# A change to a kernel

A Trainium2 kernel in Tile for eight cores. Each change is traced through the code before it is run; then its result is given, and at the end why.

## The inputs

From the reference program:

~~~python
kernel_name = 'mk_macaron_d1_jaxref_r8_1ba0fc'
_drawn_inputs = setup_float32
def setup_float32(seed: int=0):
    np.random.seed(seed)
    _w = jnp.asarray
    def _L0_attn_setup():
        import jax, jax.numpy as jnp
        import numpy as np
        DIM = 128
        HEADS = 16
        DIM_HEAD = 64
        INNER = HEADS * DIM_HEAD
        EPS = 1e-10
        def safe_softmax(s):
            m = jnp.max(s, axis=-1, keepdims=True)
            e = jnp.exp(s - m)
            return e / (jnp.sum(e, axis=-1, keepdims=True) + EPS)
        key = jax.random.key(0)
        ks = jax.random.split(key, 6)
        B, N = (4, 256)
        x = jax.random.normal(ks[0], (B, N, DIM), dtype=jnp.float32)
        s_in = 1.0 / np.sqrt(DIM)
        s_inner = 1.0 / np.sqrt(INNER)
        Wq = jax.random.uniform(ks[1], (INNER, DIM), jnp.float32, -s_in, s_in)
        Wk = jax.random.uniform(ks[2], (INNER, DIM), jnp.float32, -s_in, s_in)
        Wv = jax.random.uniform(ks[3], (INNER, DIM), jnp.float32, -s_in, s_in)
        Wo = jax.random.uniform(ks[4], (DIM, INNER), jnp.float32, -s_inner, s_inner)
        bo = jax.random.uniform(ks[5], (DIM,), jnp.float32, -s_inner, s_inner)
        return {'x': x, 'Wq': Wq, 'Wk': Wk, 'Wv': Wv, 'Wo': Wo, 'bo': bo}
    _L0_attn_in = _L0_attn_setup()
    def _L0_ffn_setup():
        import jax, jax.numpy as jnp
        import numpy as np
        TOP_K = 8
        key = jax.random.key(0)
        k0, k1, k2, k3, k4 = jax.random.split(key, 5)
        B, S, D, E, F = (4, 256, 128, 64, 96)
        scale = 0.02
        return {'hidden_states': jax.random.normal(k0, (B, S, D), dtype=jnp.float32), 'gate_w': jax.random.normal(k1, (E, D), dtype=jnp.float32) * scale, 'gate_proj': jax.random.normal(k2, (E, D, F), dtype=jnp.float32) * scale, 'up_proj': jax.random.normal(k3, (E, D, F), dtype=jnp.float32) * scale, 'down_proj': jax.random.normal(k4, (E, F, D), dtype=jnp.float32) * scale}
    _L0_ffn_in = _L0_ffn_setup()
    _d = {'L0_attn_x': _L0_attn_in['x'], 'L0_attn_Wq': _L0_attn_in['Wq'], 'L0_attn_Wk': _L0_attn_in['Wk'], 'L0_attn_Wv': _L0_attn_in['Wv'], 'L0_attn_Wo': _L0_attn_in['Wo'], 'L0_attn_bo': _L0_attn_in['bo'], 'L0_ffn_gate_w': _L0_ffn_in['gate_w'], 'L0_ffn_gate_proj': _L0_ffn_in['gate_proj'], 'L0_ffn_up_proj': _L0_ffn_in['up_proj'], 'L0_ffn_down_proj': _L0_ffn_in['down_proj']}
    _x0 = _d['L0_attn_x']
    _d['L0_attn_x'] = jax.random.normal(jax.random.fold_in(jax.random.key(0), 1), (16, 256, 128), dtype=_x0.dtype)
    del _x0
    return _d
def setup_float32(seed=0):
    import zlib
    import numpy as np
    out = dict(_drawn_inputs(seed))
    spreads = {}
    factors = {'L0_attn_Wq': 4.633,
     'L0_attn_Wk': 4.598,
     'L0_attn_bo': 2.804,
     'L0_ffn_gate_w': 8.0,
     'L0_ffn_gate_proj': 8.0,
     'L0_ffn_up_proj': 8.0,
     'L0_ffn_down_proj': 8.0}
    for name, (base, spread) in spreads.items():
        noise = np.random.default_rng([zlib.crc32(name.encode()), seed]).standard_normal(out[name].shape)
        drawn = base * np.exp(spread * noise) if base else spread * noise
        out[name] = jnp.asarray(drawn.astype(out[name].dtype))
    for name, factor in factors.items():
        out[name] = (out[name] * factor).astype(out[name].dtype)
    return out
def setup_inputs():
    return {k: jnp.asarray(v).astype(jnp.bfloat16) for k, v in setup_float32(0).items()}
~~~

## The kernel

This version passes the check below.

~~~python
from concourse import mybir
import concourse.bass as bass
from concourse.masks import make_identity
ACT = mybir.ActivationFunctionType
ALU = mybir.AluOpType
AX = mybir.AxisListType
ET = mybir.EngineType
BF = mybir.dt.bfloat16
F32 = mybir.dt.float32
PSUM = bass.MemoryType.PSUM
NCORES = 8
E, F, D = 64, 96, 128
NJ, NC3 = 16, 3
LN_EPS = 1e-5
SM_EPS = 1e-10
def input_shard_spec():
    return {"L0_attn_x": (("core_a", "core_b", "hbm"), None, None)}
def nosync(tc, later, earlier):
    tc.add_manual_dep(
        later.ins, earlier.ins.name,
        mybir.DependencyInfo(mybir.DependencyClass.NoSync, mybir.DependencyReason.DATA),
        reason="order",
    )
def kernel(tc, ins, outs):
    nc = tc.nc
    out = outs[0][:, :, :]
    ins = {k: v[tuple(slice(None) for _ in v.shape)] for k, v in ins.items()}
    x_in = ins["L0_attn_x"]
    wg_in = ins["L0_ffn_gate_proj"]
    wu_in = ins["L0_ffn_up_proj"]
    wd_in = ins["L0_ffn_down_proj"]
    with (
        tc.sbuf_pool(name="const", bufs=1) as cp,
        tc.sbuf_pool(name="work", bufs=2) as wp,
        tc.tile_pool(name="psA", bufs=6, space=PSUM) as psA,
        tc.tile_pool(name="psY", bufs=2, space=PSUM) as psY,
    ):
        sp_last = [None]
        def spdma(out, in_):
            i = nc.sync.dma_start(out=out, in_=in_)
            if sp_last[0] is not None:
                nosync(tc, i, sp_last[0])
            sp_last[0] = i
            return i
        xb = cp.tile([128, 2, 2, D], BF, name="xb")
        for b in range(2):
            spdma(xb[:, b], x_in[b].rearrange("(p c) d -> p c d", c=2))
        gwn = cp.tile([E, D], BF, name="gwn")
        spdma(gwn[:], ins["L0_ffn_gate_w"][:, :])
        wg = cp.tile([128, E * F], BF, name="wg")
        wu = cp.tile([128, E * F], BF, name="wu")
        wd = cp.tile([128, NJ, NC3 * D], BF, name="wd")
        wd_v = wd_in.rearrange("e f d -> (e f d)").rearrange("(j p q) -> p j q", p=128, q=NC3 * D)
        def load_gu(e0, e1):
            for w, src in ((wg, wg_in), (wu, wu_in)):
                spdma(w[:, e0 * F:e1 * F].rearrange("p (e f) -> p e f", f=F),
                      src[e0:e1].rearrange("e d f -> d e f"))
        def load_d(j0, j1):
            spdma(wd[:, j0:j1], wd_v[:, j0:j1])
        load_gu(0, 4)
        load_gu(4, 12)
        load_gu(12, 24)
        load_d(0, 5)
        id32 = cp.tile([128, 128], F32, name="id32")
        make_identity(nc, id32[:])
        idb = cp.tile([128, 128], BF, name="idb")
        nc.vector.tensor_copy(idb[:], id32[:])
        mhalf = cp.tile([128, 1], F32, name="mhalf")
        nc.vector.memset(mhalf[:], -0.5)
        ones1 = cp.tile([1, 128], BF, name="ones1")
        nc.vector.memset(ones1[:], 1.0)
        vones = [cp.tile([128, 2, 16, 65], BF, name=f"v{b}") for b in range(2)]
        gwT = cp.tile([128, E], F32, name="gwT")
        def prep_gate():
            pg = psA.tile([128, E], BF, name="pg", tag="a")
            nc.tensor.transpose(pg[:], gwn[:], idb[:E, :E])
            nc.vector.tensor_copy(gwT[:], pg[:])
        def layernorm(x, xh):
            st = wp.tile([128, 2, 6], F32, name="st")
            mv = wp.tile([128, 2, 2], F32, name="mv")
            for c in range(2):
                nc.vector.bn_stats(st[:, c], x[:, c])
            for c in range(2):
                nc.vector.bn_aggr(mv[:, c], st[:, c])
            ve = wp.tile([128, 2], F32, name="ve")
            nc.vector.tensor_scalar(ve[:], mv[:, :, 1], LN_EPS, None, ALU.add)
            rs = wp.tile([128, 2], F32, name="rs")
            nc.gpsimd.tensor_tensor(out=rs[:], in0=ve[:], in1=mhalf[:].to_broadcast([128, 2]), op=ALU.pow)
            for c in range(2):
                nc.vector.tensor_scalar(xh[:, c], x[:, c], mv[:, c, 0:1], rs[:, c:c + 1], ALU.subtract, ALU.mult)
        def route_x(x, xT):
            xh = wp.tile([128, 2, D], F32, name="xh32")
            layernorm(x, xh)
            pt = psA.tile([128, 2, 128], F32, name="pt", tag="a")
            for c in range(2):
                nc.tensor.transpose(pt[:, c], xh[:, c], id32[:])
            xT32 = wp.tile([128, 2, 128], F32, name="xT32")
            nc.scalar.copy(xT, pt[:].rearrange("p c t -> p (c t)"))
            nc.vector.tensor_copy(xT32[:], pt[:])
            return xT32
        def route_w(xT32, tagn, wb):
            pl = psA.tile([128, 2, E], F32, name="pl", tag="a")
            for c in range(2):
                nc.tensor.matmul(pl[:, c], lhsT=xT32[:, c], rhs=gwT[:], start=True, stop=True)
            lg = wp.tile([128, 2, E], F32, name="lg")
            nc.vector.tensor_copy(lg[:], pl[:])
            m8 = wp.tile([128, 2, 8], F32, name="m8")
            lr = wp.tile([128, 2, E], F32, name="lr")
            nm = wp.tile([128, 2], F32, name="nm")
            th = wp.tile([128, 2, E], F32, name="th")
            ee = wp.tile([128, 2, E], F32, name="ee")
            for c in range(2):
                nc.vector.max(m8[:, c], lg[:, c])
            nc.vector.tensor_scalar(nm[:], m8[:, :, 0], -0.5, None, ALU.mult)
            for c in range(2):
                nc.scalar.activation(th[:, c], lg[:, c], ACT.Tanh, bias=nm[:, c:c + 1], scale=0.5)
                nc.vector.match_replace(lr[:, c], m8[:, c], lg[:, c], -3.0e38)
            nc.vector.tensor_tensor(out=lr[:], in0=lr[:], in1=lg[:], op=ALU.not_equal)
            nc.vector.scalar_tensor_tensor(ee[:], th[:], 1.0, lr[:], ALU.add, ALU.mult)
            nc.vector.tensor_scalar(th[:], th[:], -1.0, 1.0, ALU.mult, ALU.add)
            nc.vector.reciprocal(th[:], th[:])
            nc.vector.tensor_tensor(out=ee[:], in0=ee[:], in1=th[:], op=ALU.mult)
            sm = wp.tile([128, 2], F32, name="sm")
            nc.vector.tensor_reduce(out=sm[:], in_=ee[:], axis=AX.X, op=ALU.add)
            nc.vector.reciprocal(sm[:], sm[:])
            cw = wp.tile([128, 2, E], BF, name="cw")
            for c in range(2):
                nc.vector.tensor_scalar(cw[:, c], ee[:, c], sm[:, c:c + 1], 0.5, ALU.mult, ALU.mult)
            pc = psA.tile([E, 2, 128], BF, name="pc", tag="a")
            for c in range(2):
                nc.tensor.transpose(pc[:, c], cw[:, c], idb[:])
            cwT = wp.tile([E, 256], BF, name="cwT")
            nc.vector.tensor_copy(cwT[:], pc[:].rearrange("e c t -> e (c t)"))
            dr = nc.dram_tensor(f"cw_{tagn}", [E, 256], BF)
            spdma(dr[:, :], cwT[:])
            for i in range(4):
                spdma(wb[32 * i:32 * i + 32], dr[i::4, :].unsqueeze(0).to_broadcast([32, NJ, 256]))
        wgv = wg[:].rearrange("p (j i c) -> p j c i", c=NC3, i=128)
        wuv = wu[:].rearrange("p (j i c) -> p j c i", c=NC3, i=128)
        def gu(unit, xT, n):
            j, b = unit
            su = wp.tile([128, 6, 256], BF, name="su", bufs=8)
            insts = []
            for m in range(3):
                g = psA.tile([128, 512], F32, name="g", tag="a")
                u = psA.tile([128, 512], F32, name="u", tag="a")
                for w, p in ((wgv, g), (wuv, u)):
                    if b is None:
                        nc.tensor.matmul(p[:], lhsT=w[:, j, m], rhs=xT[:], start=True, stop=True)
                    else:
                        for k in range(2):
                            q = 2 * m + k
                            nc.tensor.matmul(p[:, 256 * k:256 * k + 256], lhsT=w[:, 2 * j + q // 3, q % 3],
                                             rhs=xT[:, 256 * b:256 * b + 256], start=True, stop=True)
                s = wp.tile([128, 512], BF, name="s", bufs=4)
                insts.append(nc.scalar.activation(s[:], g[:], ACT.Silu))
                so = su[:, 2 * m:2 * m + 2].rearrange("p k t -> p (k t)")
                if m == 2:
                    ub = wp.tile([128, 512], BF, name="ub", bufs=3)
                    nc.scalar.copy(ub[:], u[:])
                    nc.vector.tensor_mul(so, s[:], ub[:])
                else:
                    nc.vector.tensor_mul(so, s[:], u[:])
            return su, insts
        def hd(unit, su, wb, y, n, last=False):
            j, b = unit
            for i in range(2):
                if b is None:
                    jj, bb, sv = j, i, su[:, i::2]
                else:
                    jj, bb, sv = 2 * j + i, b, su[:, 3 * i:3 * i + 3]
                h = wp.tile([128, 3, 256], BF, name="h", bufs=6)
                pool = (i == 0 or n % 4 == 0) and not last
                eng = nc.gpsimd if pool else nc.vector
                eng.tensor_mul(h[:], sv, wb[:, bb, jj].unsqueeze(1).to_broadcast([128, 3, 256]))
                for c3 in range(NC3):
                    for t in range(2):
                        nc.tensor.matmul(
                            y[bb][:, t], lhsT=h[:, c3, 128 * t:128 * t + 128],
                            rhs=wd[:, jj, c3 * D:c3 * D + D],
                            start=(jj == 0 and c3 == 0 and t == 0),
                            stop=(jj == NJ - 1 and c3 == NC3 - 1), skip_group_check=True)
        wnat, wT = {}, {}
        def load_attn_weights():
            for n in ("q", "k", "v"):
                wnat[n] = cp.tile([128, 8, D], BF, name=f"wn{n}")
                spdma(wnat[n][:], ins[f"L0_attn_W{n}"].rearrange("(a p) d -> p a d", p=128))
            wnat["o"] = cp.tile([128, 8, D], BF, name="wno")
            spdma(wnat["o"][:], ins["L0_attn_Wo"].rearrange("p (a d) -> p a d", d=D))
            bo2 = cp.tile([1, 2, D], BF, name="bo2")
            for c in range(2):
                spdma(bo2[:, c], ins["L0_attn_bo"].unsqueeze(0))
            return bo2
        def prep_attn_weight(n):
            wT[n] = cp.tile([128, 8, D], BF, name=f"wT{n}")
            p = psA.tile([128, 8, D], BF, name="pw", tag="a")
            for a in range(8):
                nc.tensor.transpose(p[:, a], wnat[n][:, a], idb[:])
            if n == "q":
                nc.scalar.mul(wT[n][:], p[:], 0.125)
            else:
                nc.scalar.copy(wT[n][:], p[:])
        lsv = cp.tile([128, 2, 8, 4], F32, name="lsv")
        class Attn:
            def __init__(self, b, x):
                self.b, self.x = b, x
                self.qk, self.pe, self.o = {}, {}, {}
                self.exps = []
            def pre(self):
                b = self.b
                xh = wp.tile([128, 2, D], BF, name="xhb")
                layernorm(self.x, xh)
                pt = psA.tile([128, 2, 128], BF, name="pta", tag="a")
                for c in range(2):
                    nc.tensor.transpose(pt[:, c], xh[:, c], idb[:])
                self.xT = wp.tile([128, 256], BF, name="xTa")
                nc.vector.tensor_copy(self.xT[:], pt[:].rearrange("p c t -> p (c t)"))
                self.v = vones[b]
            def vproj(self, c, hf):
                pv = psA.tile([128, 8, 64], F32, name="pv", tag="a")
                nc.tensor.matmul(pv[:].rearrange("p h d -> p (h d)"), lhsT=self.xT[:, 128 * c:128 * c + 128],
                                 rhs=wT["v"][:, 4 * hf:4 * hf + 4].rearrange("p a d -> p (a d)"),
                                 start=True, stop=True)
                nc.scalar.copy(self.v[:, c, 8 * hf:8 * hf + 8, 0:64], pv[:])
            def bias(self):
                self.po = psY.tile([128, 2, D], F32, name="po", tag="y")
                nc.tensor.matmul(self.po[:].rearrange("p c d -> p (c d)"), lhsT=ones1[:],
                                 rhs=bo2[:].rearrange("p c d -> p (c d)"),
                                 start=True, stop=False, skip_group_check=True)
            def proj(self, hp):
                pqk = psA.tile([128, 2, 256], F32, name="pqk", tag="a")
                nc.tensor.matmul(pqk[:, 0], lhsT=wT["q"][:, hp], rhs=self.xT[:], start=True, stop=True)
                nc.tensor.matmul(pqk[:, 1], lhsT=wT["k"][:, hp], rhs=self.xT[:], start=True, stop=True)
                qk = wp.tile([128, 2, 256], BF, name="qk", bufs=12)
                nc.vector.tensor_copy(qk[:], pqk[:])
                self.qk[hp] = qk
            def scores(self, hp):
                qk = self.qk.pop(hp)
                ss = [psA.tile([128, 2, 256], F32, name=f"s{h}", tag="a") for h in "ab"]
                for kc in range(2):
                    for hh, s in enumerate(ss):
                        r = slice(64 * hh, 64 * hh + 64)
                        nc.tensor.matmul(s[:, kc], lhsT=qk[r, 1, 128 * kc:128 * kc + 128], rhs=qk[r, 0],
                                         start=True, stop=True)
                pe = wp.tile([128, 2, 2, 256], BF, name="pe", bufs=4)
                for hh, s in enumerate(ss):
                    self.exps.append(nc.scalar.activation(pe[:, hh], s[:], ACT.Exp))
                self.pe[hp] = pe
            def av(self, hp):
                pe = self.pe.pop(hp)
                pav = psA.tile([128, 2, 2, 65], F32, name="pav", tag="a")
                for hh in range(2):
                    for qc in range(2):
                        for kc in range(2):
                            nc.tensor.matmul(pav[:, qc, hh], lhsT=pe[:, hh, kc, 128 * qc:128 * qc + 128],
                                             rhs=self.v[:, kc, 2 * hp + hh], start=(kc == 0), stop=(kc == 1))
                ls = lsv[:, self.b, hp].rearrange("p (q h) -> p q h", q=2).unsqueeze(3)
                nc.vector.tensor_scalar(ls, pav[:, :, :, 64:65], SM_EPS, None, ALU.add)
                o = wp.tile([128, 2, 2, 64], BF, name="o", bufs=4)
                nc.vector.reciprocal(ls, ls)
                nc.vector.tensor_mul(o[:], pav[:, :, :, 0:64], ls.to_broadcast([128, 2, 2, 64]))
                self.o[hp] = o
            def outp(self, hp):
                o = self.o.pop(hp)
                pot = psA.tile([128, 2, 128], BF, name="pot", tag="a")
                for qc in range(2):
                    nc.tensor.transpose(pot[:, qc], o[:, qc].rearrange("p h d -> p (h d)"), idb[:])
                oT = wp.tile([128, 2, 128], BF, name="oT", bufs=4)
                nc.scalar.copy(oT[:], pot[:])
                for qc in range(2):
                    nc.tensor.matmul(self.po[:, qc], lhsT=oT[:, qc], rhs=wT["o"][:, hp],
                                     start=False, stop=(hp == 7), skip_group_check=True)
        x1 = cp.tile([128, 2, 2, D], F32, name="x1")
        x2 = cp.tile([128, 2, 2, D], F32, name="x2")
        x3 = cp.tile([128, 2, 2, D], BF, name="x3")
        every = cp.tile([128, 8, 2 * 2 * D], BF, name="every")
        xTs = [cp.tile([128, 512], BF, name=f"xT{i}") for i in range(2)]
        wbs = [cp.tile([128, 2, NJ, 256], BF, name=f"wb{i}") for i in range(2)]
        t32 = [route_x(xb[:, b], xTs[0][:, 256 * b:256 * b + 256]) for b in range(2)]
        prep_gate()
        for b in range(2):
            route_w(t32[b], f"a{b}", wbs[0][:, b])
        load_gu(24, 36)
        load_gu(36, 48)
        load_d(5, 12)
        load_gu(48, 64)
        load_d(12, 16)
        bo2 = load_attn_weights()
        for b in range(2):
            nc.gpsimd.memset(vones[b][:, :, :, 64:65], 1.0)
        y = [psY.tile([128, 2, D], F32, name="y", tag="y") for _ in range(2)]
        units = [(j, None) for j in range(8)] + [(j, 0) for j in range(4, 8)] + [(j, 1) for j in range(4, 8)]
        LAG = 3
        sus, silus = {}, []
        att = [Attn(b, x1[:, b]) for b in range(2)]
        extra = {11: lambda: prep_attn_weight("q"), 12: lambda: prep_attn_weight("k"),
                 13: lambda: prep_attn_weight("v")}
        for n in range(len(units) + LAG):
            if n < len(units):
                sus[n], si = gu(units[n], xTs[0], n)
                silus += si
            if n >= LAG:
                hd(units[n - LAG], sus.pop(n - LAG), wbs[0], y, n, last=(n - LAG in (11, 14, 15)))
            if n in extra:
                extra[n]()
            if n - LAG == 11:
                nc.vector.tensor_add(x1[:, 0], y[0][:], xb[:, 0])
                att[0].pre()
            if n - LAG == 12:
                for c in range(2):
                    for hf in range(2):
                        att[0].vproj(c, hf)
                for hp in range(4):
                    att[0].proj(hp)
        nc.vector.tensor_add(x1[:, 1], y[1][:], xb[:, 1])
        prep_attn_weight("o")
        att[0].bias()
        seq = [(b, hp) for b in range(2) for hp in range(8)]
        xr = {}
        todo = [lambda hp=hp: att[0].proj(hp) for hp in range(4, 8)]
        def v1():
            for c in range(2):
                for hf in range(2):
                    att[1].vproj(c, hf)
        todo2 = [v1] + [lambda hp=hp: att[1].proj(hp) for hp in range(8)]
        def finish(b):
            nc.vector.tensor_add(x2[:, b], att[b].po[:], x1[:, b])
            t = route_x(x2[:, b], xTs[1][:, 256 * b:256 * b + 256])
            route_w(t, f"b{b}", wbs[1][:, b])
        for i in range(len(seq) + 2):
            if i < len(seq):
                b, hp = seq[i]
                att[b].scores(hp)
            if i == 1:
                att[1].pre()
                att[1].bias()
            if todo:
                todo.pop(0)()
            if i >= 2:
                for _ in range(2):
                    if todo2:
                        todo2.pop(0)()
            if 1 <= i <= len(seq):
                b, hp = seq[i - 1]
                att[b].av(hp)
            if i >= 2:
                b, hp = seq[i - 2]
                att[b].outp(hp)
                if hp == 7:
                    finish(b)
        for b in range(2):
            for e in att[b].exps:
                nosync(tc, e, silus[-1])
        exps = att[0].exps + att[1].exps
        y = [psY.tile([128, 2, D], F32, name="y", tag="y") for _ in range(2)]
        units = [(j, b) for b in range(2) for j in range(8)]
        LAG = 3
        for n in range(len(units) + LAG):
            if n < len(units):
                sus[n], si = gu(units[n], xTs[1], n)
                for s in si:
                    nosync(tc, s, exps[-1])
            if n >= LAG:
                hd(units[n - LAG], sus.pop(n - LAG), wbs[1], y, n, last=(n - LAG in (7, 14, 15)))
            if n - LAG in (7, 15):
                b = (n - LAG) // 8
                nc.vector.tensor_add(x3[:, b], y[b][:], x2[:, b])
        x3f = x3[:].rearrange("p b c d -> p (b c d)")
        with tc.collective(replica_groups=[list(range(8))], shared_outs=[every[:]], sems=1) as cc:
            (recv,) = cc.sems
            cc.remote_dma_broadcast_einops(every[:], x3f, remote_sem=recv, repeat="R p f -> S p R f")
            cc.wait_inc(recv, 16, acquire=[every[:]])
        ov = out.rearrange("(r b) (p c) d -> b p r c d", b=2, c=2)
        ev = every[:].rearrange("p r (b c d) -> b p r c d", b=2, c=2)
        for b in range(2):
            spdma(ov[b], ev[b])
~~~

## The check

Each version is built for the chip and then run in the instruction-level simulator with its race detector on. The run must end, and the outputs must be finite and agree with the reference within bounds. A version can fail by a data race, a semaphore race, a deadlock, NaN or inf, wrong values, a read of memory that it has not written, or a refusal by the build. The simulator fills memory that was never written with NaN and refuses most reads of bytes that still belong to an earlier tile. Tile gives a tile its slot at its first write; tiles of one tag take their slots in the order in which the code first writes them, while other ready work may be reordered; a deadlock over slots is found when the kernel is built.

## Change 1, to the kernel above

~~~diff
--- before.py
+++ after.py
@@ -15,12 +15,6 @@
 SM_EPS = 1e-10
 def input_shard_spec():
     return {"L0_attn_x": (("core_a", "core_b", "hbm"), None, None)}
-def nosync(tc, later, earlier):
-    tc.add_manual_dep(
-        later.ins, earlier.ins.name,
-        mybir.DependencyInfo(mybir.DependencyClass.NoSync, mybir.DependencyReason.DATA),
-        reason="order",
-    )
 def kernel(tc, ins, outs):
     nc = tc.nc
     out = outs[0][:, :, :]
@@ -34,14 +28,10 @@
         tc.sbuf_pool(name="work", bufs=2) as wp,
         tc.tile_pool(name="psA", bufs=6, space=PSUM) as psA,
         tc.tile_pool(name="psY", bufs=2, space=PSUM) as psY,
+        tc.manual_schedule(),
     ):
-        sp_last = [None]
         def spdma(out, in_):
-            i = nc.sync.dma_start(out=out, in_=in_)
-            if sp_last[0] is not None:
-                nosync(tc, i, sp_last[0])
-            sp_last[0] = i
-            return i
+            return nc.sync.dma_start(out=out, in_=in_)
         xb = cp.tile([128, 2, 2, D], BF, name="xb")
         for b in range(2):
             spdma(xb[:, b], x_in[b].rearrange("(p c) d -> p c d", c=2))
@@ -60,126 +50,169 @@
         load_gu(0, 4)
         load_gu(4, 12)
         load_gu(12, 24)
-        load_d(0, 5)
+        load_gu(24, 32)
+        load_d(0, 8)
+        warm = cp.tile([128, 1], F32, name="warm")
+        nc.vector.memset(warm[:], 0.0)
+        nc.scalar.activation(warm[:], warm[:], ACT.Silu)
         id32 = cp.tile([128, 128], F32, name="id32")
         make_identity(nc, id32[:])
         idb = cp.tile([128, 128], BF, name="idb")
-        nc.vector.tensor_copy(idb[:], id32[:])
+        nc.scalar.copy(idb[:], id32[:])
         mhalf = cp.tile([128, 1], F32, name="mhalf")
         nc.vector.memset(mhalf[:], -0.5)
         ones1 = cp.tile([1, 128], BF, name="ones1")
         nc.vector.memset(ones1[:], 1.0)
-        vones = [cp.tile([128, 2, 16, 65], BF, name=f"v{b}") for b in range(2)]
+        vt = [cp.tile([128, 2, 16, 65], BF, name=f"v{b}") for b in range(2)]
+        for b in range(2):
+            nc.gpsimd.memset(vt[b][:, :, :, 64:65], 1.0)
         gwT = cp.tile([128, E], F32, name="gwT")
-        def prep_gate():
-            pg = psA.tile([128, E], BF, name="pg", tag="a")
-            nc.tensor.transpose(pg[:], gwn[:], idb[:E, :E])
-            nc.vector.tensor_copy(gwT[:], pg[:])
-        def layernorm(x, xh):
-            st = wp.tile([128, 2, 6], F32, name="st")
-            mv = wp.tile([128, 2, 2], F32, name="mv")
-            for c in range(2):
+        def flat(ap):
+            return ap.rearrange("p a t -> p (a t)")
+        def layernorm(x, xh, C):
+            st = wp.tile([128, C, 6], F32, name=f"st{C}")
+            mv = wp.tile([128, C, 2], F32, name=f"mv{C}")
+            for c in range(C):
                 nc.vector.bn_stats(st[:, c], x[:, c])
-            for c in range(2):
+            for c in range(C):
                 nc.vector.bn_aggr(mv[:, c], st[:, c])
-            ve = wp.tile([128, 2], F32, name="ve")
-            nc.vector.tensor_scalar(ve[:], mv[:, :, 1], LN_EPS, None, ALU.add)
-            rs = wp.tile([128, 2], F32, name="rs")
-            nc.gpsimd.tensor_tensor(out=rs[:], in0=ve[:], in1=mhalf[:].to_broadcast([128, 2]), op=ALU.pow)
-            for c in range(2):
+            yield
+            rs = wp.tile([128, C], F32, name=f"rs{C}")
+            nc.vector.tensor_scalar(rs[:], mv[:, :, 1], LN_EPS, None, ALU.add)
+            for k in range(0, C, 2):
+                nc.gpsimd.tensor_tensor(out=rs[:, k:k + 2], in0=rs[:, k:k + 2], in1=mhalf[:].to_broadcast([128, 2]),
+                                        op=ALU.pow)
+            yield
+            for c in range(C):
                 nc.vector.tensor_scalar(xh[:, c], x[:, c], mv[:, c, 0:1], rs[:, c:c + 1], ALU.subtract, ALU.mult)
-        def route_x(x, xT):
-            xh = wp.tile([128, 2, D], F32, name="xh32")
-            layernorm(x, xh)
-            pt = psA.tile([128, 2, 128], F32, name="pt", tag="a")
-            for c in range(2):
-                nc.tensor.transpose(pt[:, c], xh[:, c], id32[:])
-            xT32 = wp.tile([128, 2, 128], F32, name="xT32")
-            nc.scalar.copy(xT, pt[:].rearrange("p c t -> p (c t)"))
-            nc.vector.tensor_copy(xT32[:], pt[:])
-            return xT32
-        def route_w(xT32, tagn, wb):
-            pl = psA.tile([128, 2, E], F32, name="pl", tag="a")
-            for c in range(2):
+        def route_x(x, xT, C, box):
+            xh = wp.tile([128, C, D], F32, name=f"xh{C}")
+            yield from layernorm(x, xh, C)
+            yield
+            xT32 = wp.tile([128, C, 128], F32, name=f"xT32{C}")
+            for k in range(0, C, 2):
+                pt = psA.tile([128, 2, 128], F32, name="pt", tag="a")
+                for c in range(2):
+                    nc.tensor.transpose(pt[:, c], xh[:, k + c], id32[:])
+                nc.scalar.copy(xT[:, 128 * k:128 * k + 256], flat(pt[:]))
+                nc.vector.tensor_copy(xT32[:, k:k + 2], pt[:])
+            box.append(xT32)
+        def route_w(xT32, C, tagn, wb_aps, exp=False):
+            pl = psA.tile([128, C, E], F32, name="pl", tag="a")
+            for c in range(C):
                 nc.tensor.matmul(pl[:, c], lhsT=xT32[:, c], rhs=gwT[:], start=True, stop=True)
-            lg = wp.tile([128, 2, E], F32, name="lg")
+            lg = wp.tile([128, C, E], F32, name=f"lg{C}")
             nc.vector.tensor_copy(lg[:], pl[:])
-            m8 = wp.tile([128, 2, 8], F32, name="m8")
-            lr = wp.tile([128, 2, E], F32, name="lr")
-            nm = wp.tile([128, 2], F32, name="nm")
-            th = wp.tile([128, 2, E], F32, name="th")
-            ee = wp.tile([128, 2, E], F32, name="ee")
-            for c in range(2):
+            m8 = wp.tile([128, C, 8], F32, name=f"m8{C}")
+            lr = wp.tile([128, C, E], F32, name=f"lr{C}")
+            nm = wp.tile([128, C], F32, name=f"nm{C}")
+            th = wp.tile([128, C, E], F32, name=f"th{C}")
+            ee = wp.tile([128, C, E], F32, name=f"ee{C}")
+            yield
+            for c in range(C):
                 nc.vector.max(m8[:, c], lg[:, c])
-            nc.vector.tensor_scalar(nm[:], m8[:, :, 0], -0.5, None, ALU.mult)
-            for c in range(2):
-                nc.scalar.activation(th[:, c], lg[:, c], ACT.Tanh, bias=nm[:, c:c + 1], scale=0.5)
+            nc.vector.tensor_scalar(nm[:], m8[:, :, 0], -1.0 if exp else -0.5, None, ALU.mult)
+            for c in range(C):
+                nc.scalar.activation(th[:, c], lg[:, c], ACT.Exp if exp else ACT.Tanh, bias=nm[:, c:c + 1],
+                                     scale=1.0 if exp else 0.5)
                 nc.vector.match_replace(lr[:, c], m8[:, c], lg[:, c], -3.0e38)
             nc.vector.tensor_tensor(out=lr[:], in0=lr[:], in1=lg[:], op=ALU.not_equal)
-            nc.vector.scalar_tensor_tensor(ee[:], th[:], 1.0, lr[:], ALU.add, ALU.mult)
-            nc.vector.tensor_scalar(th[:], th[:], -1.0, 1.0, ALU.mult, ALU.add)
-            nc.vector.reciprocal(th[:], th[:])
-            nc.vector.tensor_tensor(out=ee[:], in0=ee[:], in1=th[:], op=ALU.mult)
-            sm = wp.tile([128, 2], F32, name="sm")
+            yield
+            if exp:
+                nc.vector.tensor_tensor(out=ee[:], in0=th[:], in1=lr[:], op=ALU.mult)
+            else:
+                nc.vector.tensor_scalar(lg[:], th[:], -1.0, 1.0, ALU.mult, ALU.add)
+                nc.vector.scalar_tensor_tensor(ee[:], th[:], 1.0, lr[:], ALU.add, ALU.mult)
+                for k in range(0, C, 2):
+                    nc.vector.reciprocal(lg[:, k:k + 2], lg[:, k:k + 2])
+                    yield
+                nc.vector.tensor_tensor(out=ee[:], in0=ee[:], in1=lg[:], op=ALU.mult)
+            sm = wp.tile([128, C], F32, name=f"sm{C}")
             nc.vector.tensor_reduce(out=sm[:], in_=ee[:], axis=AX.X, op=ALU.add)
             nc.vector.reciprocal(sm[:], sm[:])
-            cw = wp.tile([128, 2, E], BF, name="cw")
-            for c in range(2):
+            cw = wp.tile([128, C, E], BF, name=f"cw{C}")
+            for c in range(C):
                 nc.vector.tensor_scalar(cw[:, c], ee[:, c], sm[:, c:c + 1], 0.5, ALU.mult, ALU.mult)
-            pc = psA.tile([E, 2, 128], BF, name="pc", tag="a")
-            for c in range(2):
+            yield
+            pc = psA.tile([E, C, 128], BF, name="pc", tag="a")
+            for c in range(C):
                 nc.tensor.transpose(pc[:, c], cw[:, c], idb[:])
-            cwT = wp.tile([E, 256], BF, name="cwT")
-            nc.vector.tensor_copy(cwT[:], pc[:].rearrange("e c t -> e (c t)"))
-            dr = nc.dram_tensor(f"cw_{tagn}", [E, 256], BF)
+            cwT = wp.tile([E, C * 128], BF, name=f"cwT{C}")
+            nc.vector.tensor_copy(cwT[:], flat(pc[:]))
+            dr = nc.dram_tensor(f"cw_{tagn}", [E, C * 128], BF)
             spdma(dr[:, :], cwT[:])
-            for i in range(4):
-                spdma(wb[32 * i:32 * i + 32], dr[i::4, :].unsqueeze(0).to_broadcast([32, NJ, 256]))
+            for k, wb in enumerate(wb_aps):
+                for i in range(4):
+                    spdma(wb[32 * i:32 * i + 32],
+                          dr[i::4, 256 * k:256 * k + 256].unsqueeze(0).to_broadcast([32, NJ, 256]))
         wgv = wg[:].rearrange("p (j i c) -> p j c i", c=NC3, i=128)
         wuv = wu[:].rearrange("p (j i c) -> p j c i", c=NC3, i=128)
-        def gu(unit, xT, n):
-            j, b = unit
-            su = wp.tile([128, 6, 256], BF, name="su", bufs=8)
-            insts = []
-            for m in range(3):
-                g = psA.tile([128, 512], F32, name="g", tag="a")
-                u = psA.tile([128, 512], F32, name="u", tag="a")
-                for w, p in ((wgv, g), (wuv, u)):
-                    if b is None:
-                        nc.tensor.matmul(p[:], lhsT=w[:, j, m], rhs=xT[:], start=True, stop=True)
-                    else:
-                        for k in range(2):
-                            q = 2 * m + k
-                            nc.tensor.matmul(p[:, 256 * k:256 * k + 256], lhsT=w[:, 2 * j + q // 3, q % 3],
-                                             rhs=xT[:, 256 * b:256 * b + 256], start=True, stop=True)
-                s = wp.tile([128, 512], BF, name="s", bufs=4)
-                insts.append(nc.scalar.activation(s[:], g[:], ACT.Silu))
-                so = su[:, 2 * m:2 * m + 2].rearrange("p k t -> p (k t)")
-                if m == 2:
-                    ub = wp.tile([128, 512], BF, name="ub", bufs=3)
-                    nc.scalar.copy(ub[:], u[:])
-                    nc.vector.tensor_mul(so, s[:], ub[:])
-                else:
-                    nc.vector.tensor_mul(so, s[:], u[:])
-            return su, insts
-        def hd(unit, su, wb, y, n, last=False):
-            j, b = unit
-            for i in range(2):
-                if b is None:
-                    jj, bb, sv = j, i, su[:, i::2]
-                else:
-                    jj, bb, sv = 2 * j + i, b, su[:, 3 * i:3 * i + 3]
-                h = wp.tile([128, 3, 256], BF, name="h", bufs=6)
-                pool = (i == 0 or n % 4 == 0) and not last
-                eng = nc.gpsimd if pool else nc.vector
-                eng.tensor_mul(h[:], sv, wb[:, bb, jj].unsqueeze(1).to_broadcast([128, 3, 256]))
-                for c3 in range(NC3):
-                    for t in range(2):
+        def ffn(units, xT, wb, y, hsched, dve_units, done):
+            N = len(units)
+            dsched, pool_t = {}, 0.0
+            for n in sorted(hsched):
+                for v in hsched[n]:
+                    pool_t = max(pool_t, n + 0.3)
+                    if v not in dve_units:
+                        pool_t += 0.7 * (2 if v % 4 == 0 else 1)
+                    dsched.setdefault(int(pool_t) + 1, []).append(v)
+            sus, hs = {}, {}
+            last = max(max(dsched), N - 1)
+            for n in range(last + 1):
+                downs = []
+                for v in dsched.get(n, []):
+                    j, b = units[v]
+                    for i in range(2):
+                        jj, bb = (j, i) if b is None else (2 * j + i, b)
+                        for c3 in range(NC3):
+                            for t in range(2):
+                                downs.append((v, i, jj, bb, c3, t))
+                if n < N:
+                    sus[n] = wp.tile([128, 6, 256], BF, name="su", bufs=9)
+                for m in range(3):
+                    if n < N:
+                        j, b = units[n]
+                        g = psA.tile([128, 512], F32, name="g", tag="a")
+                        u = psA.tile([128, 512], F32, name="u", tag="a")
+                        for w, p in ((wgv, g), (wuv, u)):
+                            if b is None:
+                                nc.tensor.matmul(p[:], lhsT=w[:, j, m], rhs=xT[:], start=True, stop=True)
+                            else:
+                                for k in range(2):
+                                    q = 2 * m + k
+                                    nc.tensor.matmul(p[:, 256 * k:256 * k + 256], lhsT=w[:, 2 * j + q // 3, q % 3],
+                                                     rhs=xT[:, 256 * b:256 * b + 256], start=True, stop=True)
+                        s = wp.tile([128, 512], BF, name="s", bufs=4)
+                        nc.scalar.activation(s[:], g[:], ACT.Silu)
+                        so = flat(sus[n][:, 2 * m:2 * m + 2])
+                        if m == 2:
+                            ub = wp.tile([128, 512], BF, name="ub", bufs=3)
+                            nc.scalar.copy(ub[:], u[:])
+                            nc.vector.tensor_mul(so, s[:], ub[:])
+                        else:
+                            nc.vector.tensor_mul(so, s[:], u[:])
+                    if m == 0:
+                        for v in hsched.get(n, []):
+                            j, b = units[v]
+                            for i in range(2):
+                                jj, bb = (j, i) if b is None else (2 * j + i, b)
+                                sv = sus[v][:, i::2] if b is None else sus[v][:, 3 * i:3 * i + 3]
+                                h = wp.tile([128, 3, 256], BF, name="h", bufs=10)
+                                pool = (i == 0 or v % 4 == 0) and v not in dve_units
+                                (nc.gpsimd if pool else nc.vector).tensor_mul(
+                                    h[:], sv, wb[:, bb, jj].unsqueeze(1).to_broadcast([128, 3, 256]))
+                                hs[v, i] = h
+                            del sus[v]
+                    k = (len(downs) * m) // 3
+                    for v, i, jj, bb, c3, t in downs[(len(downs) * m) // 3:(len(downs) * (m + 1)) // 3]:
                         nc.tensor.matmul(
-                            y[bb][:, t], lhsT=h[:, c3, 128 * t:128 * t + 128],
+                            y[bb][:, t], lhsT=hs[v, i][:, c3, 128 * t:128 * t + 128],
                             rhs=wd[:, jj, c3 * D:c3 * D + D],
                             start=(jj == 0 and c3 == 0 and t == 0),
                             stop=(jj == NJ - 1 and c3 == NC3 - 1), skip_group_check=True)
+                        if jj == NJ - 1 and c3 == NC3 - 1 and t == 1:
+                            done(bb)
+                    yield
         wnat, wT = {}, {}
         def load_attn_weights():
             for n in ("q", "k", "v"):
@@ -191,47 +224,59 @@
             for c in range(2):
                 spdma(bo2[:, c], ins["L0_attn_bo"].unsqueeze(0))
             return bo2
-        def prep_attn_weight(n):
-            wT[n] = cp.tile([128, 8, D], BF, name=f"wT{n}")
-            p = psA.tile([128, 8, D], BF, name="pw", tag="a")
-            for a in range(8):
-                nc.tensor.transpose(p[:, a], wnat[n][:, a], idb[:])
-            if n == "q":
-                nc.scalar.mul(wT[n][:], p[:], 0.125)
-            else:
-                nc.scalar.copy(wT[n][:], p[:])
-        lsv = cp.tile([128, 2, 8, 4], F32, name="lsv")
+        def prep_attn_weights():
+            for n in ("q", "k", "v", "o"):
+                wT[n] = cp.tile([128, 8, D], BF, name=f"wT{n}")
+                for hf in range(2):
+                    p = psA.tile([128, 4, D], BF, name="pw", tag="a")
+                    for a in range(4):
+                        nc.tensor.transpose(p[:, a], wnat[n][:, 4 * hf + a], idb[:])
+                    if n == "q":
+                        nc.scalar.mul(wT[n][:, 4 * hf:4 * hf + 4], p[:], 0.125)
+                    else:
+                        nc.scalar.copy(wT[n][:, 4 * hf:4 * hf + 4], p[:])
+                    yield
+        rl = cp.tile([128, 2, 8, 2, 2], F32, name="rl")
         class Attn:
-            def __init__(self, b, x):
-                self.b, self.x = b, x
-                self.qk, self.pe, self.o = {}, {}, {}
-                self.exps = []
-            def pre(self):
+            def __init__(self, b):
+                self.b = b
+                self.qk, self.pe, self.o, self.oT = {}, {}, {}, {}
+            def pre(self, x):
                 b = self.b
                 xh = wp.tile([128, 2, D], BF, name="xhb")
-                layernorm(self.x, xh)
+                yield from layernorm(x, xh, 2)
+                yield
                 pt = psA.tile([128, 2, 128], BF, name="pta", tag="a")
                 for c in range(2):
                     nc.tensor.transpose(pt[:, c], xh[:, c], idb[:])
                 self.xT = wp.tile([128, 256], BF, name="xTa")
-                nc.vector.tensor_copy(self.xT[:], pt[:].rearrange("p c t -> p (c t)"))
-                self.v = vones[b]
+                nc.vector.tensor_copy(self.xT[:], flat(pt[:]))
+                yield
+                for hp in range(2):
+                    self.proj(hp)
+                    yield
+                for c in range(2):
+                    for hf in range(2):
+                        self.vproj(c, hf)
+                        yield
+                self.bias()
+                for hp in range(2, 8):
+                    self.proj(hp)
+                    yield
             def vproj(self, c, hf):
                 pv = psA.tile([128, 8, 64], F32, name="pv", tag="a")
-                nc.tensor.matmul(pv[:].rearrange("p h d -> p (h d)"), lhsT=self.xT[:, 128 * c:128 * c + 128],
-                                 rhs=wT["v"][:, 4 * hf:4 * hf + 4].rearrange("p a d -> p (a d)"),
-                                 start=True, stop=True)
-                nc.scalar.copy(self.v[:, c, 8 * hf:8 * hf + 8, 0:64], pv[:])
+                nc.tensor.matmul(flat(pv[:]), lhsT=self.xT[:, 128 * c:128 * c + 128],
+                                 rhs=flat(wT["v"][:, 4 * hf:4 * hf + 4]), start=True, stop=True)
+                nc.scalar.copy(vt[self.b][:, c, 8 * hf:8 * hf + 8, 0:64], pv[:])
             def bias(self):
                 self.po = psY.tile([128, 2, D], F32, name="po", tag="y")
-                nc.tensor.matmul(self.po[:].rearrange("p c d -> p (c d)"), lhsT=ones1[:],
-                                 rhs=bo2[:].rearrange("p c d -> p (c d)"),
+                nc.tensor.matmul(flat(self.po[:]), lhsT=ones1[:], rhs=flat(bo2[:]),
                                  start=True, stop=False, skip_group_check=True)
             def proj(self, hp):
                 pqk = psA.tile([128, 2, 256], F32, name="pqk", tag="a")
                 nc.tensor.matmul(pqk[:, 0], lhsT=wT["q"][:, hp], rhs=self.xT[:], start=True, stop=True)
                 nc.tensor.matmul(pqk[:, 1], lhsT=wT["k"][:, hp], rhs=self.xT[:], start=True, stop=True)
-                qk = wp.tile([128, 2, 256], BF, name="qk", bufs=12)
+                qk = wp.tile([128, 2, 256], BF, name="qk", bufs=16)
                 nc.vector.tensor_copy(qk[:], pqk[:])
                 self.qk[hp] = qk
             def scores(self, hp):
@@ -244,7 +289,7 @@
                                          start=True, stop=True)
                 pe = wp.tile([128, 2, 2, 256], BF, name="pe", bufs=4)
                 for hh, s in enumerate(ss):
-                    self.exps.append(nc.scalar.activation(pe[:, hh], s[:], ACT.Exp))
+                    nc.scalar.activation(pe[:, hh], s[:], ACT.Exp)
                 self.pe[hp] = pe
             def av(self, hp):
                 pe = self.pe.pop(hp)
@@ -253,20 +298,23 @@
                     for qc in range(2):
                         for kc in range(2):
                             nc.tensor.matmul(pav[:, qc, hh], lhsT=pe[:, hh, kc, 128 * qc:128 * qc + 128],
-                                             rhs=self.v[:, kc, 2 * hp + hh], start=(kc == 0), stop=(kc == 1))
-                ls = lsv[:, self.b, hp].rearrange("p (q h) -> p q h", q=2).unsqueeze(3)
-                nc.vector.tensor_scalar(ls, pav[:, :, :, 64:65], SM_EPS, None, ALU.add)
+                                             rhs=vt[self.b][:, kc, 2 * hp + hh], start=(kc == 0), stop=(kc == 1))
+                r = rl[:, self.b, hp].unsqueeze(3)
+                nc.vector.tensor_scalar(r, pav[:, :, :, 64:65], SM_EPS, None, ALU.add)
+                nc.vector.reciprocal(r, r)
                 o = wp.tile([128, 2, 2, 64], BF, name="o", bufs=4)
-                nc.vector.reciprocal(ls, ls)
-                nc.vector.tensor_mul(o[:], pav[:, :, :, 0:64], ls.to_broadcast([128, 2, 2, 64]))
+                nc.vector.tensor_mul(o[:], pav[:, :, :, 0:64], r.to_broadcast([128, 2, 2, 64]))
                 self.o[hp] = o
-            def outp(self, hp):
+            def outt(self, hp):
                 o = self.o.pop(hp)
                 pot = psA.tile([128, 2, 128], BF, name="pot", tag="a")
                 for qc in range(2):
                     nc.tensor.transpose(pot[:, qc], o[:, qc].rearrange("p h d -> p (h d)"), idb[:])
                 oT = wp.tile([128, 2, 128], BF, name="oT", bufs=4)
                 nc.scalar.copy(oT[:], pot[:])
+                self.oT[hp] = oT
+            def outp(self, hp):
+                oT = self.oT.pop(hp)
                 for qc in range(2):
                     nc.tensor.matmul(self.po[:, qc], lhsT=oT[:, qc], rhs=wT["o"][:, hp],
                                      start=False, stop=(hp == 7), skip_group_check=True)
@@ -275,96 +323,79 @@
         x3 = cp.tile([128, 2, 2, D], BF, name="x3")
         every = cp.tile([128, 8, 2 * 2 * D], BF, name="every")
         xTs = [cp.tile([128, 512], BF, name=f"xT{i}") for i in range(2)]
-        wbs = [cp.tile([128, 2, NJ, 256], BF, name=f"wb{i}") for i in range(2)]
-        t32 = [route_x(xb[:, b], xTs[0][:, 256 * b:256 * b + 256]) for b in range(2)]
-        prep_gate()
-        for b in range(2):
-            route_w(t32[b], f"a{b}", wbs[0][:, b])
-        load_gu(24, 36)
-        load_gu(36, 48)
-        load_d(5, 12)
-        load_gu(48, 64)
-        load_d(12, 16)
-        bo2 = load_attn_weights()
-        for b in range(2):
-            nc.gpsimd.memset(vones[b][:, :, :, 64:65], 1.0)
-        y = [psY.tile([128, 2, D], F32, name="y", tag="y") for _ in range(2)]
-        units = [(j, None) for j in range(8)] + [(j, 0) for j in range(4, 8)] + [(j, 1) for j in range(4, 8)]
-        LAG = 3
-        sus, silus = {}, []
-        att = [Attn(b, x1[:, b]) for b in range(2)]
-        extra = {11: lambda: prep_attn_weight("q"), 12: lambda: prep_attn_weight("k"),
-                 13: lambda: prep_attn_weight("v")}
-        for n in range(len(units) + LAG):
-            if n < len(units):
-                sus[n], si = gu(units[n], xTs[0], n)
-                silus += si
-            if n >= LAG:
-                hd(units[n - LAG], sus.pop(n - LAG), wbs[0], y, n, last=(n - LAG in (11, 14, 15)))
-            if n in extra:
-                extra[n]()
-            if n - LAG == 11:
-                nc.vector.tensor_add(x1[:, 0], y[0][:], xb[:, 0])
-                att[0].pre()
-            if n - LAG == 12:
-                for c in range(2):
-                    for hf in range(2):
-                        att[0].vproj(c, hf)
-                for hp in range(4):
-                    att[0].proj(hp)
-        nc.vector.tensor_add(x1[:, 1], y[1][:], xb[:, 1])
-        prep_attn_weight("o")
-        att[0].bias()
+        wbs = [cp.tile([128, 2, NJ, 256], BF, name="wb")] * 2
+        jobs = []
+        def drive(main, starts={}):
+            for k, _ in enumerate(main):
+                for f in starts.get(k, []):
+                    jobs.append(f())
+                for g in list(jobs):
+                    if next(g, jobs) is jobs:
+                        jobs.remove(g)
+        box = []
+        for _ in route_x(xb[:].rearrange("p b c d -> p (b c) d"), xTs[0], 4, box):
+            pass
+        def start():
+            pg = psA.tile([128, E], BF, name="pg", tag="a")
+            nc.tensor.transpose(pg[:], gwn[:], idb[:E, :E])
+            nc.vector.tensor_copy(gwT[:], pg[:])
+            yield from route_w(box[0], 4, "a", [wbs[0][:, b] for b in range(2)])
+        def loads():
+            load_gu(32, 44)
+            load_gu(44, 56)
+            load_d(8, 16)
+            load_gu(56, 64)
+            return
+            yield
+        bo2 = None
+        def aloads():
+            nonlocal bo2
+            bo2 = load_attn_weights()
+            yield
+        att = [Attn(b) for b in range(2)]
+        def done1(b):
+            nc.vector.tensor_add(x1[:, b], y1[b][:], xb[:, b])
+            jobs.append(att[b].pre(x1[:, b]))
+        y1 = [psY.tile([128, 2, D], F32, name="y", tag="y") for _ in range(2)]
+        units1 = [(j, None) for j in range(6)] + [(j, 0) for j in range(3, 8)] + [(j, 1) for j in range(3, 8)]
+        hs1 = {6: [0], 7: [1, 2], 8: [3, 4], 9: [5, 6], 10: [7, 8], 11: [9, 10], 12: [11], 13: [12], 14: [13], 15: [14],
+               16: [15]}
+        drive(ffn(units1, xTs[0], wbs[0], y1, hs1, (2, 6, 10, 14, 15), done1),
+              {0: [start], 7: [loads], 9: [aloads], 30: [prep_attn_weights]})
+        def route2(b):
+            nc.vector.tensor_add(x2[:, b], att[b].po[:], x1[:, b])
+            bx = []
+            yield from route_x(x2[:, b], xTs[1][:, 256 * b:256 * b + 256], 2, bx)
+            yield
+            yield from route_w(bx[0], 2, f"b{b}", [wbs[1][:, b]], exp=(b == 0))
         seq = [(b, hp) for b in range(2) for hp in range(8)]
-        xr = {}
-        todo = [lambda hp=hp: att[0].proj(hp) for hp in range(4, 8)]
-        def v1():
-            for c in range(2):
-                for hf in range(2):
-                    att[1].vproj(c, hf)
-        todo2 = [v1] + [lambda hp=hp: att[1].proj(hp) for hp in range(8)]
-        def finish(b):
-            nc.vector.tensor_add(x2[:, b], att[b].po[:], x1[:, b])
-            t = route_x(x2[:, b], xTs[1][:, 256 * b:256 * b + 256])
-            route_w(t, f"b{b}", wbs[1][:, b])
-        for i in range(len(seq) + 2):
+        def astep(i):
             if i < len(seq):
-                b, hp = seq[i]
-                att[b].scores(hp)
-            if i == 1:
-                att[1].pre()
-                att[1].bias()
-            if todo:
-                todo.pop(0)()
-            if i >= 2:
-                for _ in range(2):
-                    if todo2:
-                        todo2.pop(0)()
+                att[seq[i][0]].scores(seq[i][1])
             if 1 <= i <= len(seq):
-                b, hp = seq[i - 1]
-                att[b].av(hp)
-            if i >= 2:
-                b, hp = seq[i - 2]
-                att[b].outp(hp)
-                if hp == 7:
-                    finish(b)
-        for b in range(2):
-            for e in att[b].exps:
-                nosync(tc, e, silus[-1])
-        exps = att[0].exps + att[1].exps
-        y = [psY.tile([128, 2, D], F32, name="y", tag="y") for _ in range(2)]
-        units = [(j, b) for b in range(2) for j in range(8)]
-        LAG = 3
-        for n in range(len(units) + LAG):
-            if n < len(units):
-                sus[n], si = gu(units[n], xTs[1], n)
-                for s in si:
-                    nosync(tc, s, exps[-1])
-            if n >= LAG:
-                hd(units[n - LAG], sus.pop(n - LAG), wbs[1], y, n, last=(n - LAG in (7, 14, 15)))
-            if n - LAG in (7, 15):
-                b = (n - LAG) // 8
-                nc.vector.tensor_add(x3[:, b], y[b][:], x2[:, b])
+                att[seq[i - 1][0]].av(seq[i - 1][1])
+            if 3 <= i < len(seq) + 3:
+                att[seq[i - 3][0]].outt(seq[i - 3][1])
+            if i >= 4:
+                att[seq[i - 4][0]].outp(seq[i - 4][1])
+                if seq[i - 4][1] == 7:
+                    jobs.append(route2(seq[i - 4][0]))
+        def amain():
+            for i in range(len(seq)):
+                astep(i)
+                yield
+        def atail():
+            for i in range(len(seq), len(seq) + 4):
+                astep(i)
+                yield
+        drive(amain())
+        def done2(b):
+            nc.vector.tensor_add(x3[:, b], y2[b][:], x2[:, b])
+        y2 = [psY.tile([128, 2, D], F32, name="y", tag="y") for _ in range(2)]
+        units2 = [(j, b) for b in range(2) for j in range(8)]
+        hs2 = {n + 1: [n] for n in range(16)}
+        jobs.append(atail())
+        drive(ffn(units2, xTs[1], wbs[1], y2, hs2, (14, 15), done2))
         x3f = x3[:].rearrange("p b c d -> p (b c d)")
         with tc.collective(replica_groups=[list(range(8))], shared_outs=[every[:]], sems=1) as cc:
             (recv,) = cc.sems
~~~

### Trace

**Step 1. The hunks in order.**
- `nosync` and `sp_last` go; `tc.manual_schedule()` enters; `spdma` is a bare SP DMA.
- The first loads reach experts 0–31 and `wd` j 0–7. `warm` is new, `idb` is copied on ScalarE, and `vt` ones are set early.
- `layernorm`, `route_x`, `route_w` become generators with width C, tags such as `xh4` and `lg2`, and an `exp` branch.
- `gu`/`hd` become `ffn`, with `hsched`, computed `dsched`, `su` bufs 9, `h` bufs 10.
- `prep_attn_weights` uses half tiles; `Attn.pre` yields; `qk` bufs 16; `outt` is split from `outp`; `rl` replaces `lsv`.
- `wbs` is one tile twice; `drive` and `jobs` interleave.

**Step 2. Initial loads against units.** `(j i c)` gives 384 columns, four experts, per j. Units 0–5 are `(j, None)`, experts 0–23; unit 6 is `(3, 0)`, experts 24–31. Both are loaded up front. Unit 7 reads experts 32–39 at tick 21 (tick = 3n+m), and `loads` runs at tick 7. `wd` j 8 is first read by unit 7's downs, later still. Every byte is written first in the code. Coverage: jj 0–5 for both b, then 6–15 for each b; complete.

**Step 3. The routing.** Job `start` makes `gwT` before `pl`. Its segments fall at ticks 0–5, and `wb` is filled at tick 5, while h(0) reads it at tick 18. `pl` is [128,4,64] fp32, 1 KiB, one bank; `pc` is 1 KiB. Does `lg[:] = 1 - th` destroy live logits? `match_replace` and the `not_equal` line have read them earlier. The `exp` branch gives exp(lg−max) directly, which equals (1+t)/(1−t); the sum and 0.5 follow as before. The in-place pow on `rs` has both operands in SBUF, legal for GpSimd.

**Step 4. `dsched` for the first ffn.** pool_t runs 7.7, 8.4, 8.4, 9.1, 10.5, 11.2, 11.2, 11.9, 13.3, then about 14.0 at unit 9. That last value decides a step, so the rounding matters. 6.3+1.4 is a tie that rounds down to 7.699999999999999. In units of 2^-49 the later sums end 0x1A999999999998 at unit 8; adding 0.7 gives 0x1BFFFFFFFFFFFE.6, below 0x1C000000000000. So int is 13, and units 9, 10 land in step 14. Result: 8:[0], 9:[1,2], 10:[3], 11:[4], 12:[5,6,7], 14:[8,9,10], 15:[11], 17:[12..15].

**Step 5. Does `pre(0)` finish the values before `scores` and `av`?** Unit 10 is the last third of step 14, so `done1(0)` is at tick 44. Segments 0–2 are layernorm, 3 the transpose, 4–5 proj 0–1, 6–9 the four `vproj`. Segment 9 falls on tick 53, the ffn's last (step 17, m=2). `astep(1)` calls `av(0)`, which reads both kc of `vt[0]`; all are written. Had unit 10 slipped to step 15, the read would have met unwritten bytes; by the rounding it does not. Segment 10 runs `bias` and proj 2 after `astep(0)`, and `scores(2)` comes at `astep(2)`.

For att[1], segment 0 is tick 53, segment s follows `astep(s-1)`. proj 0 follows `astep(3)`, the last vproj `astep(8)`, proj 7 `astep(14)`; their uses are `astep` 8, 9 and 15. Each is ahead by one or more.

**Step 6. psY slots.** First writes run y1[0], y1[1], po0, po1, y2[0], y2[1]. po0 follows the x1[0] add at tick 44; po1 follows the add at tick 53; y2[0] follows route2(0), queued at `astep(11)`; y2[1] waits for route2(1), which starts at tick 4 of the second ffn, and unit 8's downs are about step 11. No tile waits on a later reader of its predecessor.

**Step 7. `h` with 10 slots.** h(v) takes slots of unit v−5. h(6) is coded at step 9, before unit 1's downs of step 9; h(10) at step 11, while unit 5's downs are in step 12. In a single global order this would need up to 14 tiles. Do the engine queues close a cycle?
- At h(6) VectorE waits, and PE goes on to tick 28 with `g`, `u` slots free; unit 1 drains there.
- At h(10) VectorE stands behind `mul` of tick 33. PE must pass ticks 34, 35 and `g`, `u` of tick 36. `prep_attn_weights` (ticks 30–37) adds one `pw` per tick. Blocked by VectorE is only u34: g tiles, `pw`, and u35 (m == 2, `nc.scalar.copy(ub[:], u[:])`) are freed by ScalarE. Five of six psA slots can free, and s33–s36 fit four `s` slots. Tick 36's first 12 of 36 downs are exactly unit 5, which frees h(10)'s slots.
- h(8) waits on GpSimd for unit 3, step 10, and PE needs nothing later from GpSimd. h(13) finds unit 8 in step 14, m=0.

A fixed rotation of psA slots would put u36 on u34 and close a cycle; so would strictly global issue. Slots come from whichever are free, and queues are per engine; how `manual_schedule` issues across engines is not printed, and the Trainium skill does not say. No cycle in the printed engine orders.

**Step 8. `su`, second ffn, other tags.** `su` at step n reuses unit n−9, whose h is at latest three steps earlier than needed (unit 6 at step 9, reused at 15). In the second ffn h(v) is at v+1 and unit v−5 drains by v−2. `pe` holds 2 of 4, `o` 3 of 4, `oT` 2 of 4, `qk` 16 for 16 projections.

**Step 9. Shared `wb`.** route2(0) rewrites `wb[:,0]` at tick 2 of the second ffn; all first-ffn h reads are earlier in code and tracked by Tile. h(0) of the second ffn reads at tick 3. For b=1 the write is at tick 12, its read at step 9. xTs[1] halves are written before ticks 0 and 24.

**Step 10. Space.** Const bytes: 96,576. Work: C=4 large tiles 19,456, C=2 9,728, small tiles 1,216, `su` 27,648, `h` 15,360, `s`+`ub` 7,168, `qk` 16,384, `pe` 8,192, the rest 6,144. Total 207,872 against about 212,992, the 208 KiB that the SBUF page leaves usable on trn2. It fits by about 5,000.

**Step 11. Flags and banks.** `start` appears only at jj 0, c3 0, t 0; the PSUM page says this clears the bank's bits, so t=1 overwrites, then adds. y tiles have banks of their own, so the x1[0] add does not meet y1[1] writes.

**Step 12. Weighing.** No unwritten read, value change or race is found. The riskiest access is h(10)'s slot reuse, closed by `nc.scalar.copy(ub[:], u[:])` and the first third of step 12's downs; `av(0)` reading `vt[0]` is next, closed by tick 53. The forecast is a pass, with a slot deadlock at build as the main alternative.

Verdict before the run: it passes the check (chance of passing: 69 in 100).

### Result

The version passed the check.

## Why change 1 passed

A near version was refused by the build:

~~~text
AssertionError: tensor_tensor on nc.gpsimd: divide with in0 dt.float32, in1 dt.float32 and out dt.float32 has no Pool-engine datapath: with a floating-point out the Pool engine runs only pow, or add, subtract and mult on floating-point inputs (neuron-cc: NCC_IBIR766 "the Pool engine only supports pow/add/subtract/mult for float TensorTensor", or NCC_IXCG966 / NCC_IXCG083 when in0 is a 32- or 64-bit integer); use nc.vector.tensor_tensor
~~~

From that version to this one (the hunks that bear on the fault; 3 others are left out):

~~~diff
--- before.py
+++ after.py
@@ -77,5 +79,9 @@
             yield
             rs = wp.tile([128, C], F32, name=f"rs{C}")
-            nc.vector.tensor_scalar(rs[:], mv[:, :, 1], LN_EPS, -0.5, ALU.add, ALU.pow)
+            nc.vector.tensor_scalar(rs[:], mv[:, :, 1], LN_EPS, None, ALU.add)
+            for k in range(0, C, 2):
+                nc.gpsimd.tensor_tensor(out=rs[:, k:k + 2], in0=rs[:, k:k + 2], in1=mhalf[:].to_broadcast([128, 2]),
+                                        op=ALU.pow)
+            yield
             for c in range(C):
                 nc.vector.tensor_scalar(xh[:, c], x[:, c], mv[:, c, 0:1], rs[:, c:c + 1], ALU.subtract, ALU.mult)
@@ -106,14 +112,20 @@
             for c in range(C):
                 nc.vector.max(m8[:, c], lg[:, c])
-            nc.vector.tensor_scalar(nm[:], m8[:, :, 0], -0.5, None, ALU.mult)
-            for c in range(C):
-                nc.scalar.activation(th[:, c], lg[:, c], ACT.Tanh, bias=nm[:, c:c + 1], scale=0.5)
+            nc.vector.tensor_scalar(nm[:], m8[:, :, 0], -1.0 if exp else -0.5, None, ALU.mult)
+            for c in range(C):
+                nc.scalar.activation(th[:, c], lg[:, c], ACT.Exp if exp else ACT.Tanh, bias=nm[:, c:c + 1],
+                                     scale=1.0 if exp else 0.5)
                 nc.vector.match_replace(lr[:, c], m8[:, c], lg[:, c], -3.0e38)
             nc.vector.tensor_tensor(out=lr[:], in0=lr[:], in1=lg[:], op=ALU.not_equal)
             yield
-            nc.vector.tensor_scalar(lg[:], th[:], -1.0, 1.0, ALU.mult, ALU.add)
-            nc.vector.scalar_tensor_tensor(ee[:], th[:], 1.0, lr[:], ALU.add, ALU.mult)
-            nc.gpsimd.tensor_tensor(out=ee[:], in0=ee[:], in1=lg[:], op=ALU.divide)
-            yield
+            if exp:
+                nc.vector.tensor_tensor(out=ee[:], in0=th[:], in1=lr[:], op=ALU.mult)
+            else:
+                nc.vector.tensor_scalar(lg[:], th[:], -1.0, 1.0, ALU.mult, ALU.add)
+                nc.vector.scalar_tensor_tensor(ee[:], th[:], 1.0, lr[:], ALU.add, ALU.mult)
+                for k in range(0, C, 2):
+                    nc.vector.reciprocal(lg[:, k:k + 2], lg[:, k:k + 2])
+                    yield
+                nc.vector.tensor_tensor(out=ee[:], in0=ee[:], in1=lg[:], op=ALU.mult)
             sm = wp.tile([128, C], F32, name=f"sm{C}")
             nc.vector.tensor_reduce(out=sm[:], in_=ee[:], axis=AX.X, op=ALU.add)
@@ -312,5 +324,5 @@
         every = cp.tile([128, 8, 2 * 2 * D], BF, name="every")
         xTs = [cp.tile([128, 512], BF, name=f"xT{i}") for i in range(2)]
-        wbs = [cp.tile([128, 2, NJ, 256], BF, name=f"wb{i}") for i in range(2)]
+        wbs = [cp.tile([128, 2, NJ, 256], BF, name="wb")] * 2
         jobs = []
         def drive(main, starts={}):
~~~

The rule comes from the message: with a floating-point output, the Pool engine's `tensor_tensor` runs only pow, add, subtract and mult. The near version issued `nc.gpsimd.tensor_tensor(out=ee[:], in0=ee[:], in1=lg[:], op=ALU.divide)`, all float32, and was refused. This version forms the quotient with `nc.vector.reciprocal(lg[:, k:k + 2], lg[:, k:k + 2])` and a VectorE multiply, or needs none when `exp` holds. The Pool `tensor_tensor` in layernorm, which the near version did not have, uses `op=ALU.pow`, which the message allows.

Two other margins are narrow.

- Space: `[cp.tile([128, 2, NJ, 256], BF, name="wb")] * 2` makes one 16,384-byte tile. The sum is 208,000 bytes of the about 208 KiB that the SBUF page leaves usable. With a second such tile it would be 224,384; that refusal was not run.
- Order: `int(pool_t) + 1` puts unit 10 in step 14, because the sum stays just under 14. So `done1(0)` comes at tick 44 and proj 2 is coded after `astep(0)`, ahead of the `qk.pop(hp)` of `scores(2)` in `astep(2)`.

The single `wb` is rewritten by halves, `wb[:, 0]` at tick 2 of the second ffn and `wb[:, 1]` at tick 12, after every first-ffn read and before the first reads of the halves at ticks 3 and 27.

On a chip. No chip run of this version is shown, and a pass in the simulator leaves that open.

The trace in hindsight. The forecast was right. Steps 5 and 7 decided it.

- Step 5, "the read would have met unwritten bytes": false. A slip puts `done1(0)` at tick 46 and the vproj for kc 1, heads 0–7, after `astep(0)`, before `av(0)`. What fails is `qk.pop(2)` in `scores(2)`, since proj 2 would follow `astep(2)`.
- Step 8, "unit 6 at step 9, reused at 15": that gap is six steps; the three-step cases are unit 0, steps 6 and 9, and unit 1, steps 7 and 10.
- Step 10, "Const bytes: 96,576": 96,704 with the 32-byte padding its small tiles use; total 208,000, spare about 4,800.

Step 3 closed the Pool pow on memory alone; the message supplies the operation rule. Step 7 guessed at `manual_schedule`; the pass settles that no slot deadlock was found.

To carry over. When elementwise work is placed on the Pool engine, check the operation as well as the operands' memory: by the message, a float `tensor_tensor` there has no divide, while pow is allowed.
